# A change to a kernel

A Trainium2 kernel in raw Bass. Each change is traced through the code before it is run; then its result is given, and at the end why.

## The inputs

The reference program's inputs, by name, type and shape:

~~~text
L0_attn_x: float32 [8, 512, 128]
L0_attn_Wq: float32 [128, 128]
L0_attn_bq: float32 [128]
L0_attn_Wk: float32 [128, 128]
L0_attn_bk: float32 [128]
L0_attn_Wv: float32 [128, 128]
L0_attn_bv: float32 [128]
L0_attn_Wo: float32 [128, 128]
L0_attn_bo: float32 [128]
L0_ffn_W1: float32 [512, 128]
L0_ffn_b1: float32 [512]
L0_ffn_W2: float32 [128, 512]
L0_ffn_b2: float32 [128]
~~~

## The kernel

This version passes the check below.

~~~python
from contextlib import ExitStack
import numpy as np
import concourse.bass as bass
from concourse import mybir
ALU = mybir.AluOpType
ACT = mybir.ActivationFunctionType
AX_X = mybir.AxisListType.X
F32 = mybir.dt.float32
F16 = mybir.dt.float16
BF16 = mybir.dt.bfloat16
P = 128
B, S, D = 8, 512, 128
H = 16
DH = D // H
F = 512
T = S // P
FT = F // P
NST = 3
QUAD = 4
NQ = H // QUAD
LEAD = 6
PARTS = 3
ROWS = PARTS * PARTS * DH
LN_EPS = 1e-5
Q_EPS = 1e-5
SCALE = float(DH) ** -0.5
STACK_DMAS = 1 + PARTS
STACK_LANDED = 16 * STACK_DMAS
SIDE = {
    (0, 0): ("attn_T",), (0, 2): ("heads_T",),
    (1, 0): ("k",), (1, 2): ("q",),
    (2, 1): ("max_T",), (2, 2): ("ffn1_T",),
    (3, 1): ("ffn1_up", 0), (3, 2): ("ffn1_up", 1),
    (4, 0): ("ffn1_up", 2), (4, 1): ("ffn1_up", 3), (4, 2): ("heads_T",),
    (5, 0): ("ffn1_down", 0), (5, 1): ("ffn1_down", 1), (5, 2): ("ffn1_down", 2),
    (6, 0): ("ffn1_down", 3), (6, 1): ("max_T",), (6, 2): ("out_T",),
    (7, 0): ("v",), (7, 2): ("out",),
    (8, 2): ("heads_T",),
    (9, 2): ("ffn2_T",),
    (10, 1): ("max_T",), (10, 2): ("ffn2_up", 0),
    (11, 0): ("ffn2_up", 1), (11, 1): ("ffn2_up", 2), (11, 2): ("ffn2_up", 3),
    (12, 0): ("ffn2_down", 0), (12, 1): ("ffn2_down", 1), (12, 2): ("heads_T",),
    (13, 0): ("ffn2_down", 2), (13, 1): ("ffn2_down", 3),
    (14, 1): ("max_T",),
}
BANK = {"attn_T": 0, "ffn1_T": 0, "ffn2_T": 0, "heads_T": 0, "out_T": 0, "k": 1, "q": 0, "v": 0, "out": 1, "max_T": 0,
        "ffn1_up": None, "ffn2_up": None, "ffn1_down": 1, "ffn2_down": 1}
LN = {
    (0, 0): ("stats", "ffn1"), (1, 1): ("apply", "ffn1"),
    (7, 1): ("stats", "attn"), (10, 0): ("apply", "attn"),
    (8, 0): ("stats", "ffn2"), (9, 1): ("apply", "ffn2"),
}
class Phase:
    def __init__(self, i, core=True, next_max=True, ffn1=True, proj=True, post=True):
        self.i, self.core, self.next_max, self.ffn1, self.proj, self.post = i, core, next_max, ffn1, proj, post
    def batch(self, kind):
        return self.i + {"ffn1": 2, "proj": 1, "post": -1}[kind]
    def side(self, step, slot):
        found = SIDE.get((step, slot))
        if found is None:
            return None
        name, arg = found[0], found[1] if len(found) > 1 else 0
        if name == "max_T":
            quad = self.i * NQ + (step // QUAD + 1)
            on = self.core and (step < H - QUAD or self.next_max)
            return (name, arg, quad) if on else None
        if name == "heads_T":
            quad = self.i * NQ + step // QUAD - 2
            on = self.post if step < 2 * QUAD else self.core
            return (name, (step // QUAD - 2) % NQ, quad) if on else None
        kind = {"ffn1": "ffn1", "ffn2": "post", "out": "post"}.get(name.split("_")[0], "proj")
        on = {"ffn1": self.ffn1, "proj": self.proj, "post": self.post}[kind]
        return (name, arg, self.batch(kind)) if on else None
    def ln(self, step, slot):
        found = LN.get((step, slot))
        if found is None:
            return None
        what, which = found
        kind = {"ffn1": "ffn1", "attn": "ffn1", "ffn2": "post"}[which]
        on = {"ffn1": self.ffn1, "post": self.post}[kind]
        return (what, which, self.batch(kind)) if on else None
    def last_side(self, bank):
        found = [self.side(s, c) for s in range(H) for c in range(3)]
        return [x for x in found if x and bank_of(x) == bank][-1]
PROLOGUE = ([("ffn1_T", 0, 0)] + [("ffn1_up", n, 0) for n in range(FT)] + [("ffn1_down", n, 0) for n in range(T)]
            + [("attn_T", 0, 0), ("k", 0, 0), ("q", 0, 0), ("v", 0, 0)]
            + [("ffn1_T", 0, 1)] + [("ffn1_up", n, 1) for n in range(FT)] + [("ffn1_down", n, 1) for n in range(T)])
FIRST = dict(post=False)
BEFORE_LAST = dict(ffn1=False)
LAST = dict(next_max=False, ffn1=False, proj=False)
DRAIN = dict(core=False, next_max=False, ffn1=False, proj=False)
LOOP = (1, B - 2)
def bank_of(use):
    bank = BANK[use[0]]
    return 1 - use[1] % 2 if bank is None else bank
def wait(engine, semaphore, value):
    if not isinstance(value, int) or value > 0:
        engine.wait_ge(semaphore, value)
def phases(loop):
    yield Phase(0, **FIRST)
    with loop(*LOOP) as i:
        yield Phase(i)
    yield Phase(B - 2, **BEFORE_LAST)
    yield Phase(B - 1, **LAST)
    yield Phase(B, **DRAIN)
def macaron_layer(nc, x, wq, bq, wk, bk, wv, bv, wo, bo, w1, b1, w2, b2, ident, rope_cos, rope_sin, out):
    with ExitStack() as ctx:
        def sb(name, shape, dt=F32):
            return ctx.enter_context(nc.sbuf_tensor(name, shape, dt))
        def psum(name, shape, dt=F32):
            return ctx.enter_context(nc.psum_tensor(name, shape, dt))
        def sem(name):
            return ctx.enter_context(nc.semaphore(name))
        resid = sb("resid", [P, B * T, D])
        probs = sb("probs", [P, 2 * QUAD, T, S])
        q_stack = sb("q_stack", [P, H, S], BF16)
        k_stack = sb("k_stack", [P, H, S], BF16)
        v_heads = sb("v_heads", [P, T, H, 32])
        v_next = sb("v_next", [P, T, D])
        hidden = sb("hidden", [P, FT, S])
        w1_raw = sb("w1_raw", [P, F])
        w2_raw = sb("w2_raw", [P, FT, D])
        w1_q = sb("w1_q", [P, F], F16)
        w2_q = sb("w2_q", [P, FT, D])
        w_proj = sb("w_proj", [P, 4, D])
        b1_col = sb("b1_col", [P, FT])
        bqk_col = sb("bqk_col", [P, 2])
        rows = sb("rows", [P, 3, D])
        b2_half = sb("b2_half", [P, 1, D])
        ident_f = sb("ident_f", [P, P])
        ident_b = sb("ident_b", [P, P], BF16)
        ones_f = sb("ones_f", [P, P])
        cos_t = sb("cos_t", [P, S])
        sin_t = sb("sin_t", [P, S])
        abs_sum = sb("abs_sum", [P, 2])
        thr = sb("thr", [P, 3, 2])
        is_low = sb("is_low", [P, F])
        is_high = sb("is_high", [P, F])
        minus_half = sb("minus_half", [P, T])
        normed = {n: sb(f"normed_{n}", [P, T, D]) for n in ("ffn1", "attn", "ffn2")}
        stats = {n: sb(f"stats_{n}", [P, T, 6]) for n in normed}
        mean_var = {n: sb(f"mean_var_{n}", [P, T, 2]) for n in normed}
        var_eps = {n: sb(f"var_eps_{n}", [P, T]) for n in normed}
        rstd = {n: sb(f"rstd_{n}", [P, T]) for n in normed}
        xb = {n: sb(f"xb_{n}", [P, T, D]) for n in ("ffn1", "out", "ffn2")}
        x_hi = sb("x_hi", [P, S], F16)
        x_lo = sb("x_lo", [P, S], F16)
        x_T = sb("x_T", [P, S])
        qk = {n: sb(f"{n}_32", [P, S]) for n in "qk"}
        qk_swap = {n: sb(f"{n}_swap", [P, S]) for n in "qk"}
        qk_parts = {n: sb(f"{n}_parts", [P, PARTS, S], BF16) for n in "qk"}
        rope_a = sb("rope_a", [P, S])
        rope_b = sb("rope_b", [P, S])
        maxima = sb("maxima", [P, QUAD * T])
        max_rest = sb("max_rest", [P, QUAD * T])
        max_rest2 = sb("max_rest2", [P, QUAD * T])
        max_parts = sb("max_parts", [P, PARTS, QUAD * T], BF16)
        max_T = sb("max_T", [PARTS * QUAD * T, P], BF16)
        heads = sb("heads", [P, S])
        sums_inv = sb("sums_inv", [P, T, QUAD])
        attn_out = sb("attn_out", [P, T, H, DH])
        attn_T = sb("attn_T", [P, S])
        scores_T = psum("scores_T", [P, NST, S])
        scores = psum("scores", [P, 2, S])
        heads_acc = psum("heads_acc", [P, S])
        side = psum("side", [P, 2, S])
        scratch = {n: nc.dram_tensor(f"{n}_scratch", [DH, PARTS, H, S], BF16, kind="Internal").ap() for n in "qk"}
        s_x0 = sem("x0_landed")
        s_x = sem("x_landed")
        s_ident = sem("ident_landed")
        s_w1 = sem("w1_landed")
        s_w2 = sem("w2_landed")
        s_const = sem("consts_landed")
        s_minus_half = sem("minus_half_set")
        s_ones = sem("ones_set")
        s_k_fill = sem("k_stack_filled")
        s_v_fill = sem("v_heads_filled_with_constants")
        s_b2 = sem("b2_landed")
        s_b2h = sem("b2_half_ready")
        s_ident_b = sem("ident_b_ready")
        s_abs = sem("abs_sum_ready")
        s_gamma = sem("gamma_in_psum")
        s_thr = sem("thresholds_done")
        s_wq = sem("weights_quantised")
        s_stats = {n: sem(f"stats_done_{n}") for n in normed}
        s_var = {n: sem(f"var_ready_{n}") for n in normed}
        s_vareps = {n: sem(f"var_eps_ready_{n}") for n in normed}
        s_rstd = {n: sem(f"rstd_ready_{n}") for n in normed}
        s_normed = {n: sem(f"normed_{n}_ready") for n in normed}
        s_xb = {n: sem(f"xb_{n}_ready") for n in xb}
        s_T = {n: sem(f"normed_T_{n}_in_psum") for n in normed}
        s_hi = {n: sem(f"x_hi_{n}_ready") for n in ("ffn1", "ffn2")}
        s_lo = {n: sem(f"x_lo_{n}_ready") for n in ("ffn1", "ffn2")}
        s_up = {n: sem(f"up_{n}_in_psum") for n in ("ffn1", "ffn2")}
        s_hid = {n: sem(f"hidden_{n}_ready") for n in ("ffn1", "ffn2")}
        s_down = {n: sem(f"down_{n}_in_psum") for n in ("ffn1", "ffn2")}
        s_x1 = sem("x1_ready")
        s_x2 = sem("x2_ready")
        s_y = sem("y_ready")
        s_xT = sem("x_T_ready")
        s_qk_psum = {n: sem(f"{n}_in_psum") for n in "qk"}
        s_qk = {n: sem(f"{n}_32_ready") for n in "qk"}
        s_swap = {n: sem(f"{n}_swap_landed") for n in "qk"}
        s_rope = {n: sem(f"{n}_rope_steps") for n in "qk"}
        s_scratch = {n: sem(f"{n}_scratch_landed") for n in "qk"}
        s_stack = sem("stack_landed")
        s_v_psum = sem("v_in_psum")
        s_v_next = sem("v_next_ready")
        s_v_heads = sem("v_heads_filled")
        s_scores = sem("scores_in_psum")
        s_max = sem("maxima_done")
        s_split = sem("max_split_steps")
        s_maxT_psum = sem("max_T_in_psum")
        s_maxT = sem("max_T_ready")
        s_maxrow = sem("max_rows_landed")
        s_scoresT = sem("scores_T_in_psum")
        s_exp = sem("probs_ready")
        s_pv = sem("heads_acc_done")
        s_heads = sem("heads_ready")
        s_headsT = sem("heads_T_in_psum")
        s_inv = sem("sums_inv_ready")
        s_attn = sem("attn_out_ready")
        s_outT_psum = sem("attn_T_in_psum")
        s_outT = sem("attn_T_ready")
        s_out_psum = sem("out_in_psum")
        s_stored = sem("y_stored")
        s_gate = {n: sem(f"gate_{n}") for n in ("sp", "pe", "dve", "pool")}
        def alone(engine, name, semaphore, value):
            if not isinstance(value, int) or value > 0:
                engine.wait_ge(semaphore, value)
                if not isinstance(value, int):
                    engine.sem_inc(s_gate[name])
        CONST_DMAS = 11
        SPLIT_STEPS = 5
        ROPE_STEPS = 7
        def side_read(name, arg, index):
            if name == "max_T":
                return s_maxT, index + 1
            if name == "heads_T":
                return s_attn, index + 1
            if name in ("q", "k"):
                return s_qk[name], index + 1
            if name in ("ffn1_up", "ffn2_up"):
                return s_hid[name[:4]], index * FT + (arg + 1)
            if name in ("ffn1_T", "ffn2_T"):
                return s_lo[name[:4]], index + 1
            return {"attn_T": s_xT, "v": s_v_next, "out_T": s_outT, "out": s_x2,
                    "ffn1_down": s_x1, "ffn2_down": s_y}[name], index + 1
        block = ctx.enter_context(nc.Block())
        def batch_rows(j):
            return resid[:, bass.ds(j * T, T), :]
        def tile_rows(j, t):
            return resid[:, bass.ds(j * T + t, 1), :].rearrange("p o d -> p (o d)")
        @block.sync
        def _(sp):
            sp.dma_start(resid[:, 0:T, :], x[0].rearrange("(p t) d -> p t d", t=T)).then_inc(s_x0, 16)
            sp.dma_start(w1_raw[:], w1).then_inc(s_w1, 16)
            sp.dma_start(w2_raw[:], w2.rearrange("(n p) d -> p n d", p=P)).then_inc(s_w2, 16)
            sp.dma_start(ident_f[:], ident).then_inc(s_ident, 16)
            sp.dma_start(rows[:, 2, :], b2.partition_broadcast(P)).then_inc(s_b2, 16)
            for n, w in enumerate((wq, wk, wv, wo)):
                sp.dma_start(w_proj[:, n, :], w).then_inc(s_const, 16)
            sp.dma_start(b1_col[:], b1).then_inc(s_const, 16)
            for n, b in enumerate((bq, bk)):
                sp.dma_start(bqk_col[:, n:n + 1], b).then_inc(s_const, 16)
            for n, b in enumerate((bv, bo)):
                sp.dma_start(rows[:, n, :], b.partition_broadcast(P)).then_inc(s_const, 16)
            sp.dma_start(cos_t[:], rope_cos).then_inc(s_const, 16)
            sp.dma_start(sin_t[:], rope_sin).then_inc(s_const, 16)
            for j in range(1, B):
                sp.dma_start(resid[:, j * T:(j + 1) * T, :], x[j].rearrange("(p t) d -> p t d", t=T)).then_inc(s_x, 16)
            def swap(n, j):
                sp.wait_ge(s_qk[n], j + 1)
                sp.dma_start(qk_swap[n][0:P:2, :], qk[n][1:P:2, :]).then_inc(s_swap[n], 16)
                sp.dma_start(qk_swap[n][1:P:2, :], qk[n][0:P:2, :]).then_inc(s_swap[n], 16)
            def to_scratch(n, j):
                alone(sp, "sp", s_rope[n], (j + 1) * ROPE_STEPS)
                wait(sp, s_stack, j * (NQ * STACK_LANDED))
                sp.dma_start(scratch[n].rearrange("d c h t -> h d c t"), qk_parts[n][:]).then_inc(s_scratch[n], 16)
            def stack(j, g):
                hs = slice(g * QUAD, (g + 1) * QUAD)
                alone(sp, "sp", s_scratch["k"], (j + 1) * 16)
                alone(sp, "sp", s_scratch["q"], (j + 1) * 16)
                alone(sp, "sp", s_scoresT, j * (H * T) + T * (QUAD * (g + 1) - H))
                wait(sp, s_stack, (j * NQ + g) * STACK_LANDED)
                src = scratch["q"][:, :, hs, :].rearrange("d c h t -> (d c) (h t)")
                src = bass.AP(src.tensor, src.offset, [[0, PARTS]] + [list(y) for y in src.ap])
                sp.dma_start(q_stack[0:ROWS, hs, :].rearrange("p h t -> p (h t)"), src).then_inc(s_stack, 16)
                for a in range(PARTS):
                    src = scratch["k"][:, a, hs, :].rearrange("d h t -> d (h t)")
                    src = bass.AP(src.tensor, src.offset, [list(src.ap[0]), [0, PARTS], list(src.ap[1])])
                    rows_a = slice(a * DH * PARTS, (a + 1) * DH * PARTS)
                    sp.dma_start(k_stack[rows_a, hs, :].rearrange("p h t -> p (h t)"), src).then_inc(s_stack, 16)
            def max_row(i, g):
                alone(sp, "sp", s_maxT, i * NQ + (g + 1))
                wait(sp, s_maxrow, (i * NQ + g) * 16)
                sp.dma_start(q_stack[ROWS:ROWS + PARTS, g * QUAD:(g + 1) * QUAD, :], max_T[:]).then_inc(s_maxrow, 16)
            sp.wait_ge(s_k_fill, 1)
            swap("k", 0)
            swap("q", 0)
            to_scratch("k", 0)
            to_scratch("q", 0)
            for g in range(NQ):
                stack(0, g)
            max_row(0, 0)
            for ph in phases(sp.Fori):
                i = ph.i
                if ph.proj:
                    swap("k", i + 1)
                    swap("q", i + 1)
                if ph.core:
                    max_row(i, 1)
                    max_row(i, 2)
                if ph.proj:
                    to_scratch("k", i + 1)
                    to_scratch("q", i + 1)
                    stack(i + 1, 0)
                    stack(i + 1, 1)
                if ph.core:
                    max_row(i, 3)
                if ph.proj:
                    stack(i + 1, 2)
                if ph.next_max:
                    max_row(i + 1, 0)
                if ph.post:
                    alone(sp, "sp", s_y, i)
                    sp.dma_start(out[bass.ds(i - 1, 1)].rearrange("b (p t) d -> p (b t) d", t=T),
                                 batch_rows(i - 1)).then_inc(s_stored, 16)
                if ph.proj:
                    stack(i + 1, 3)
            sp.wait_ge(s_stored, 16 * B)
        @block.tensor
        def _(pe):
            def scores_of(i, s, tiles):
                if s % QUAD == 0 and 0 in tiles:
                    pe.wait_ge(s_stack, (i * NQ + (s // QUAD + 1)) * STACK_LANDED)
                for t in tiles:
                    wait(pe, s_max, (i * H + s) * T + (t - 1))
                    pe.matmul(scores[:, t % 2, :], q_stack[0:ROWS, s, t * P:(t + 1) * P], k_stack[0:ROWS, s, :],
                              start=True, stop=True).then_inc(s_scores, 1)
            def scores_T_of(i, s, t):
                n = s * T + t
                if s % QUAD == 0 and t == 0:
                    pe.wait_ge(s_maxrow, (i * NQ + (s // QUAD + 1)) * 16)
                wait(pe, s_exp, i * (H * T) + (n if n == 0 else n - NST + 1))
                pe.matmul(scores_T[:, n % NST, :], k_stack[0:ROWS + PARTS, s, t * P:(t + 1) * P],
                          q_stack[0:ROWS + PARTS, s, :], start=True, stop=True).then_inc(s_scoresT, 1)
            def values(quad, g, kt):
                if kt == 0:
                    pe.wait_ge(s_exp, (quad + 1) * (T * QUAD))
                    pe.wait_ge(s_v_heads, quad + 1)
                    wait(pe, s_heads, quad)
                for j in range(QUAD):
                    mm = pe.matmul(heads_acc[32 * j:32 * j + 32, :], v_heads[:, kt, g * QUAD + j, :],
                                   probs[:, (g % 2) * QUAD + j, kt, :], start=(kt == 0), stop=(kt == T - 1))
                if kt == T - 1:
                    mm.then_inc(s_pv, 1)
            last = [None, None]
            def side_work(use):
                if use is None:
                    return
                name, arg, index = use
                b = bank_of(use)
                if last[b] is not None and not (name.endswith("_down") and arg):
                    pe.wait_ge(*side_read(*last[b]))
                last[b] = use
                which = name.split("_")[0]
                if name == "max_T":
                    alone(pe, "pe", s_split, (index + 1) * SPLIT_STEPS)
                    pe.transpose(side[:, b, :].bitcast(BF16)[0:PARTS * QUAD * T, 0:P], max_parts[:].rearrange("p c n -> p (c n)"),
                                 ident_b[:]).then_inc(s_maxT_psum, 1)
                elif name == "heads_T":
                    pe.wait_ge(s_heads, index + 1)
                    for t in range(T):
                        mm = pe.transpose(side[:, b, t * P:(t + 1) * P], heads[:, t * P:(t + 1) * P], ident_f[:])
                    mm.then_inc(s_headsT, 1)
                elif name == "out_T":
                    pe.wait_ge(s_attn, (index + 1) * NQ)
                    for t in range(T):
                        mm = pe.transpose(side[:, b, t * P:(t + 1) * P],
                                          attn_out[:, t, :, :].rearrange("p h d -> p (h d)"), ident_f[:])
                    mm.then_inc(s_outT_psum, 1)
                elif name in ("ffn1_T", "attn_T", "ffn2_T"):
                    pe.wait_ge(s_normed[which], (index + 1) * T)
                    for t in range(T):
                        mm = pe.transpose(side[:, b, t * P:(t + 1) * P], normed[which][:, t, :], ident_f[:])
                    mm.then_inc(s_T[which], 1)
                elif name in ("q", "k"):
                    pe.wait_ge(s_xT, index + 1)
                    pe.matmul(side[:, b, :], w_proj[:, "qk".index(name), :], x_T[:], start=True,
                              stop=True).then_inc(s_qk_psum[name], 1)
                elif name in ("v", "out"):
                    lhs, w = (x_T, 2) if name == "v" else (attn_T, 3)
                    pe.wait_ge(s_xT if name == "v" else s_outT, index + 1)
                    for t in range(T):
                        mm = pe.matmul(side[:, b, t * P:(t + 1) * P], lhs[:, t * P:(t + 1) * P], w_proj[:, w, :],
                                       start=True, stop=True)
                    mm.then_inc(s_v_psum if name == "v" else s_out_psum, 1)
                elif name.endswith("_up"):
                    pe.wait_ge(s_lo[which], index + 1)
                    for n, part in enumerate((x_hi, x_lo)):
                        mm = pe.matmul(side[:, b, :], w1_q[:, arg * P:(arg + 1) * P], part[:], start=(n == 0), stop=(n == 1))
                    mm.then_inc(s_up[which], 1)
                elif name.endswith("_down"):
                    if arg == 0:
                        pe.wait_ge(s_hid[which], (index + 1) * FT)
                    for n in range(FT):
                        mm = pe.matmul(side[:, b, arg * P:(arg + 1) * P], hidden[:, n, arg * P:(arg + 1) * P],
                                       w2_q[:, n, :], start=(n == 0), stop=(n == FT - 1))
                    if arg == T - 1:
                        mm.then_inc(s_down[which], 1)
            pe.wait_ge(s_abs, 2)
            pe.wait_ge(s_ones, 1)
            pe.matmul(side[:, 0, 0:2], ones_f[:], abs_sum[:], start=True, stop=True).then_inc(s_gamma, 1)
            pe.wait_ge(s_thr, 1)
            pe.wait_ge(s_wq, 2)
            pe.wait_ge(s_ident_b, 1)
            pe.wait_ge(s_ident, 16)
            pe.wait_ge(s_const, 16 * CONST_DMAS)
            for use in PROLOGUE:
                side_work(use)
            for s in range(LEAD):
                scores_of(0, s, (0, 1, 2, 3))
                if s == QUAD:
                    side_work(("max_T", 0, 0))
            for ph in phases(pe.Fori):
                i = ph.i
                if not isinstance(i, int) or i > 0:
                    last[:] = [Phase(i - 1, **(LAST if ph.i is B else {})).last_side(b) for b in range(2)]
                for s in range(H):
                    ahead = ph.core and (s < H - LEAD or ph.next_max)
                    ia, sa = (i, s + LEAD) if s < H - LEAD else (i + 1, s + LEAD - H)
                    def scores_pair(t):
                        if ph.core:
                            scores_T_of(i, s, t)
                        if ahead:
                            scores_of(ia, sa, (t,))
                    scores_pair(0)
                    if ph.core:
                        scores_T_of(i, s, 1)
                    side_work(ph.side(s, 0))
                    if ahead:
                        scores_of(ia, sa, (1,))
                    scores_pair(2)
                    side_work(ph.side(s, 1))
                    scores_pair(3)
                    if ph.post if s < QUAD else ph.core:
                        values(i * NQ + (s // QUAD - 1), (s // QUAD - 1) % NQ, s % QUAD)
                    side_work(ph.side(s, 2))
        @block.scalar
        def _(act):
            def side_part(use):
                if use is None:
                    return
                name, arg, index = use
                b = bank_of(use)
                which = name.split("_")[0]
                if name == "max_T":
                    act.wait_ge(s_maxT_psum, index + 1)
                    wait(act, s_maxrow, index * 16)
                    act.activation(max_T[:], side[:, b, :].bitcast(BF16)[0:PARTS * QUAD * T, 0:P], ACT.Copy).then_inc(s_maxT, 1)
                elif name == "attn_T":
                    act.wait_ge(s_T["attn"], index + 1)
                    act.activation(x_T[:], side[:, b, :], ACT.Copy).then_inc(s_xT, 1)
                elif name in ("ffn1_T", "ffn2_T"):
                    act.wait_ge(s_T[which], index + 1)
                    act.activation(x_hi[:], side[:, b, :], ACT.Copy).then_inc(s_hi[which], 1)
                elif name in ("q", "k"):
                    act.wait_ge(s_qk_psum[name], index + 1)
                    wait(act, s_rope[name], index * ROPE_STEPS)
                    n = "qk".index(name)
                    act.activation(qk[name][:], side[:, b, :], ACT.Identity, bias=bqk_col[:, n:n + 1]).then_inc(s_qk[name], 1)
                elif name.endswith("_up"):
                    act.wait_ge(s_up[which], index * FT + (arg + 1))
                    act.activation(hidden[:, arg, :], side[:, b, :], ACT.Relu, bias=b1_col[:, arg:arg + 1]).then_inc(s_hid[which], 1)
                elif name == "out_T":
                    act.wait_ge(s_outT_psum, index + 1)
                    act.activation(attn_T[:], side[:, b, :], ACT.Copy).then_inc(s_outT, 1)
            def exps(i, s, t):
                n = s * T + t
                if s % QUAD == 0 and t == 0:
                    wait(act, s_pv, i * NQ + (s // QUAD - 1))
                act.wait_ge(s_scoresT, i * (H * T) + (n + 1))
                act.activation(probs[:, s % (2 * QUAD), t, :], scores_T[:, n % NST, :], ACT.Exp,
                               scale=SCALE).then_inc(s_exp, 1)
            def take_heads(quad):
                act.wait_ge(s_pv, quad + 1)
                wait(act, s_headsT, quad)
                act.activation(heads[:], heads_acc[:], ACT.Copy).then_inc(s_heads, 1)
            act.wait_ge(s_w1, 16)
            act.activation(hidden[:, 0, :], w1_raw[:], ACT.Abs, accum_out=abs_sum[:, 0:1]).then_inc(s_abs, 1)
            act.wait_ge(s_w2, 16)
            act.activation(hidden[:, 1, :], w2_raw[:].rearrange("p n d -> p (n d)"), ACT.Abs,
                           accum_out=abs_sum[:, 1:2]).then_inc(s_abs, 1)
            act.wait_ge(s_const, 16 * CONST_DMAS)
            for use in PROLOGUE:
                side_part(use)
            side_part(("max_T", 0, 0))
            for ph in phases(act.Fori):
                i = ph.i
                for s in range(H):
                    if ph.core:
                        exps(i, s, 0)
                    if s % QUAD == 0 and (ph.post if s < 2 * QUAD else ph.core):
                        take_heads(i * NQ + (s // QUAD - 2))
                    if ph.core:
                        exps(i, s, 1)
                    side_part(ph.side(s, 0))
                    if ph.core:
                        exps(i, s, 2)
                    side_part(ph.side(s, 1))
                    if ph.core:
                        exps(i, s, 3)
                    side_part(ph.side(s, 2))
        @block.vector
        def _(dve):
            def ln_stats(n, j):
                if n == "ffn1":
                    dve.wait_ge(*((s_x0, 16) if isinstance(j, int) and j == 0 else (s_x, 16 * (B - 1))))
                else:
                    alone(dve, "dve", s_x1 if n == "attn" else s_x2, j + 1)
                for t in range(T):
                    dve.bn_stats(stats[n][:, t, :], tile_rows(j, t)).then_inc(s_stats[n], 1)
                alone(dve, "dve", s_stats[n], (j + 1) * T)
                for t in range(T):
                    dve.bn_aggr(mean_var[n][:, t, :], stats[n][:, t, :]).then_inc(s_var[n], 1)
            def ln_apply(n, j):
                dve.wait_ge(s_rstd[n], j + 1)
                dve.wait_ge(s_var[n], (j + 1) * T)
                wait(dve, s_T[n], j)
                for t in range(T):
                    dve.tensor_scalar(normed[n][:, t, :], tile_rows(j, t), mean_var[n][:, t, 0:1],
                                      rstd[n][:, t:t + 1], ALU.subtract, ALU.mult).then_inc(s_normed[n], 1)
            def norm(use):
                if use is not None:
                    what, n, j = use
                    (ln_stats if what == "stats" else ln_apply)(n, j)
            def max_of(i, s, tiles):
                for t in tiles:
                    dve.wait_ge(s_scores, (i * H + s) * T + (t + 1))
                    if s % QUAD == 0 and t == 0:
                        wait(dve, s_split, (i * NQ + s // QUAD) * SPLIT_STEPS)
                    c = (s % QUAD) * T + t
                    dve.tensor_reduce(maxima[:, c:c + 1], scores[:, t % 2, :], AX_X, ALU.max).then_inc(s_max, 1)
            def split_max(quad):
                n = quad * SPLIT_STEPS
                dve.wait_ge(s_max, (quad + 1) * (QUAD * T))
                wait(dve, s_maxT_psum, quad)
                dve.tensor_copy(max_parts[:, 0, :], maxima[:]).then_inc(s_split, 1)
                dve.wait_ge(s_split, n + 1)
                dve.tensor_tensor(max_rest[:], maxima[:], max_parts[:, 0, :], ALU.subtract).then_inc(s_split, 1)
                dve.wait_ge(s_split, n + 2)
                dve.tensor_copy(max_parts[:, 1, :], max_rest[:]).then_inc(s_split, 1)
                dve.wait_ge(s_split, n + 3)
                dve.tensor_tensor(max_rest2[:], max_rest[:], max_parts[:, 1, :], ALU.subtract).then_inc(s_split, 1)
                dve.wait_ge(s_split, n + 4)
                dve.tensor_copy(max_parts[:, 2, :], max_rest2[:]).then_inc(s_split, 1)
            def side_part(use):
                if use is None:
                    return
                name, arg, index = use
                b = bank_of(use)
                which = name.split("_")[0]
                if name == "heads_T":
                    per_head = side[:, b, :].rearrange("p (t j c) -> p t j c", t=T, j=QUAD)
                    g = arg
                    dve.wait_ge(s_headsT, index + 1)
                    dve.reciprocal(sums_inv[:], per_head[:, :, :, DH]).then_inc(s_inv, 1)
                    dve.wait_ge(s_inv, index + 1)
                    dve.tensor_tensor(attn_out[:, :, g * QUAD:(g + 1) * QUAD, :], per_head[:, :, :, 0:DH],
                                      sums_inv[:].unsqueeze(3).to_broadcast([P, T, QUAD, DH]),
                                      ALU.mult).then_inc(s_attn, 1)
                elif name in ("ffn1_T", "ffn2_T"):
                    dve.wait_ge(s_hi[which], index + 1)
                    dve.tensor_tensor(x_lo[:], side[:, b, :], x_hi[:], ALU.subtract).then_inc(s_lo[which], 1)
                elif name == "v":
                    dve.wait_ge(s_v_psum, index + 1)
                    wait(dve, s_v_heads, index * NQ)
                    dve.tensor_tensor(v_next[:], side[:, b, :].rearrange("p (t d) -> p t d", t=T), rows[:, 0:1, :].to_broadcast([P, T, D]),
                                      ALU.add).then_inc(s_v_next, 1)
                elif name == "out":
                    dve.wait_ge(s_out_psum, index + 1)
                    dve.wait_ge(s_xb["out"], index + 1)
                    dve.tensor_tensor(batch_rows(index), side[:, b, :].rearrange("p (t d) -> p t d", t=T), xb["out"][:], ALU.add).then_inc(s_x2, 1)
                elif name.endswith("_down") and arg == T - 1:
                    dve.wait_ge(s_down[which], index + 1)
                    dve.wait_ge(s_xb[which], index + 1)
                    dve.tensor_tensor(batch_rows(index), side[:, b, :].rearrange("p (t d) -> p t d", t=T), xb[which][:], ALU.add)\
                       .then_inc(s_x1 if which == "ffn1" else s_y, 1)
            dve.memset(ones_f[:], 1.0).then_inc(s_ones, 1)
            dve.memset(minus_half[:], -0.5).then_inc(s_minus_half, 1)
            norm(("stats", "ffn1", 0))
            dve.memset(k_stack[64:96, :, :], -1.0).then_inc(s_k_fill, 1)
            dve.wait_ge(s_ident, 16)
            dve.tensor_copy(ident_b[:], ident_f[:]).then_inc(s_ident_b, 1)
            dve.wait_ge(s_b2, 16)
            dve.tensor_scalar(b2_half[:], rows[:, 2:3, :], 0.5, None, ALU.mult).then_inc(s_b2h, 1)
            norm(("apply", "ffn1", 0))
            dve.wait_ge(s_gamma, 1)
            dve.tensor_scalar(thr[:, 0, :], side[:, 0, 0:2], 1.0 / (F * D), Q_EPS, ALU.mult, ALU.add).then_inc(s_thr, 1)
            dve.wait_ge(s_thr, 1)
            dve.tensor_scalar(thr[:, 1, :], thr[:, 0, :], 0.5, None, ALU.mult).then_inc(s_thr, 1)
            dve.tensor_scalar(thr[:, 2, :], thr[:, 0, :], -0.5, None, ALU.mult).then_inc(s_thr, 1)
            dve.wait_ge(s_thr, 3)
            dve.tensor_scalar(is_low[:], w1_raw[:], thr[:, 2, 0:1], None, ALU.is_lt).then_inc(s_thr, 1)
            dve.wait_ge(s_thr, 4)
            dve.scalar_tensor_tensor(out=w1_q[:], in0=w1_raw[:], scalar=thr[:, 1, 0:1], in1=is_low[:],
                                     op0=ALU.is_gt, op1=ALU.subtract).then_inc(s_wq, 1)
            dve.wait_ge(s_wq, 1)
            w2_flat = w2_raw[:].rearrange("p n d -> p (n d)")
            dve.tensor_scalar(is_low[:], w2_flat, thr[:, 2, 1:2], 0.5, ALU.is_lt, ALU.mult).then_inc(s_thr, 1)
            dve.tensor_scalar(is_high[:], w2_flat, thr[:, 1, 1:2], 0.5, ALU.is_gt, ALU.mult).then_inc(s_thr, 1)
            dve.wait_ge(s_thr, 6)
            dve.tensor_tensor(w2_q[:].rearrange("p n d -> p (n d)"), is_high[:], is_low[:], ALU.subtract).then_inc(s_wq, 1)
            dve.wait_ge(s_const, 16 * CONST_DMAS)
            dve.memset(v_heads[:], 0.0).then_inc(s_v_fill, 1)
            dve.wait_ge(s_v_fill, 1)
            dve.memset(v_heads[:, :, :, DH], 1.0).then_inc(s_v_fill, 1)
            for use in PROLOGUE:
                side_part(use)
                if use[0] == "ffn1_down" and use[1] == T - 1:
                    norm(("stats", "attn", use[2]))
                    norm(("apply", "attn", use[2]))
                    if use[2] == 0:
                        norm(("stats", "ffn1", 1))
                        norm(("apply", "ffn1", 1))
            for s in range(LEAD):
                max_of(0, s, (0, 1, 2, 3))
                if s == QUAD - 1:
                    split_max(0)
            for ph in phases(dve.Fori):
                i = ph.i
                for s in range(H):
                    ahead = ph.core and (s < H - LEAD or ph.next_max)
                    ia, sa = (i, s + LEAD) if s < H - LEAD else (i + 1, s + LEAD - H)
                    if ahead:
                        max_of(ia, sa, (0,))
                    side_part(ph.side(s, 0))
                    norm(ph.ln(s, 0))
                    if ahead:
                        max_of(ia, sa, (1, 2))
                    side_part(ph.side(s, 1))
                    norm(ph.ln(s, 1))
                    if ahead:
                        max_of(ia, sa, (3,))
                        if sa % QUAD == QUAD - 1:
                            split_max(ia * NQ + sa // QUAD)
                    side_part(ph.side(s, 2))
                    norm(ph.ln(s, 2))
        @block.gpsimd
        def _(pool):
            def inv_std(n, j):
                pool.wait_ge(s_var[n], (j + 1) * T)
                alone(pool, "pool", s_normed[n], j * T)
                pool.tensor_scalar(var_eps[n][:], mean_var[n][:, :, 1], LN_EPS, None, ALU.add).then_inc(s_vareps[n], 1)
                pool.wait_ge(s_vareps[n], j + 1)
                pool.tensor_tensor(rstd[n][:], var_eps[n][:], minus_half[:], ALU.pow).then_inc(s_rstd[n], 1)
            def add_bias(n, j):
                ready, used, bias = {"ffn1": (None, s_x1, b2_half[:]), "out": (s_x1, s_x2, rows[:, 1:2, :]),
                                     "ffn2": (s_x2, s_y, b2_half[:])}[n]
                if ready is None:
                    pool.wait_ge(*((s_x0, 16) if isinstance(j, int) and j == 0 else (s_x, 16 * (B - 1))))
                else:
                    pool.wait_ge(ready, j + 1)
                alone(pool, "pool", used, j)
                pool.tensor_tensor(xb[n][:], batch_rows(j), bias.to_broadcast([P, T, D]), ALU.add).then_inc(s_xb[n], 1)
            def rotate(n, j):
                done = j * ROPE_STEPS
                pool.wait_ge(s_qk[n], j + 1)
                other, count = ("q", done) if n == "k" else ("k", done + ROPE_STEPS)
                wait(pool, s_rope[other], count)
                pool.tensor_tensor(rope_a[:], qk[n][:], cos_t[:], ALU.mult).then_inc(s_rope[n], 1)
                pool.wait_ge(s_swap[n], (j + 1) * 32)
                pool.tensor_tensor(rope_b[:], qk_swap[n][:], sin_t[:], ALU.mult).then_inc(s_rope[n], 1)
                pool.wait_ge(s_rope[n], done + 2)
                pool.tensor_tensor(rope_a[:], rope_a[:], rope_b[:], ALU.add).then_inc(s_rope[n], 1)
                pool.wait_ge(s_rope[n], done + 3)
                alone(pool, "pool", s_scratch[n], j * 16)
                pool.tensor_scalar(qk_parts[n][:, 0, :], rope_a[:], 1.0, 0.0, ALU.mult, ALU.add).then_inc(s_rope[n], 1)
                pool.wait_ge(s_rope[n], done + 4)
                pool.tensor_tensor(rope_b[:], rope_a[:], qk_parts[n][:, 0, :], ALU.subtract).then_inc(s_rope[n], 1)
                alone(pool, "pool", s_rope[n], done + 5)
                pool.tensor_scalar(qk_parts[n][:, 1, :], rope_b[:], 1.0, 0.0, ALU.mult, ALU.add).then_inc(s_rope[n], 1)
                pool.wait_ge(s_rope[n], done + 6)
                pool.tensor_tensor(qk_parts[n][:, 2, :], rope_b[:], qk_parts[n][:, 1, :], ALU.subtract).then_inc(s_rope[n], 1)
            def fill_values(j, g):
                pool.wait_ge(s_v_next, j + 1)
                alone(pool, "pool", s_pv, j * NQ + (g + 1 - NQ))
                pool.tensor_scalar(v_heads[:, :, g * QUAD:(g + 1) * QUAD, 0:DH],
                                   v_next[:].rearrange("p t (h c) -> p t h c", h=H)[:, :, g * QUAD:(g + 1) * QUAD, :],
                                   1.0, 0.0, ALU.mult, ALU.add).then_inc(s_v_heads, 1)
            pool.wait_ge(s_minus_half, 1)
            inv_std("ffn1", 0)
            pool.wait_ge(s_b2h, 1)
            add_bias("ffn1", 0)
            inv_std("attn", 0)
            inv_std("ffn1", 1)
            add_bias("ffn1", 1)
            pool.wait_ge(s_const, 16 * CONST_DMAS)
            rotate("k", 0)
            rotate("q", 0)
            pool.wait_ge(s_v_fill, 2)
            fill_values(0, 0)
            fill_values(0, 1)
            inv_std("attn", 1)
            for ph in phases(pool.Fori):
                i = ph.i
                if ph.core:
                    fill_values(i, 2)
                if ph.ffn1:
                    inv_std("ffn1", i + 2)
                    add_bias("ffn1", i + 2)
                if ph.proj:
                    rotate("k", i + 1)
                if ph.core:
                    fill_values(i, 3)
                if ph.post:
                    add_bias("out", i - 1)
                if ph.proj:
                    rotate("q", i + 1)
                if ph.ffn1:
                    inv_std("attn", i + 2)
                if ph.post:
                    inv_std("ffn2", i - 1)
                    add_bias("ffn2", i - 1)
                if ph.proj:
                    fill_values(i + 1, 0)
                    fill_values(i + 1, 1)
def kernel(**inputs):
    import concourse.bacc as bacc
    from concourse.bass_utils import run_bass_kernel_spmd
    def given(name, transpose=False):
        a = np.asarray(inputs[name])
        return np.ascontiguousarray(a.T if transpose else a)
    position = (np.arange(P)[None, :] * T + np.arange(T)[:, None]).reshape(-1).astype(np.float32)
    channel = np.arange(D) % DH
    inv_freq = (1.0 / np.float32(10000.0) ** (np.arange(0, DH, 2, dtype=np.float32) / np.float32(DH))).astype(np.float32)
    theta = (position[None, :] * inv_freq[channel // 2][:, None]).astype(np.float32)
    sign = np.where(channel % 2 == 0, -1.0, 1.0).astype(np.float32)[:, None]
    arrays = {
        "x": given("L0_attn_x"),
        "wq": given("L0_attn_Wq", True), "bq": given("L0_attn_bq").reshape(D, 1),
        "wk": given("L0_attn_Wk", True), "bk": given("L0_attn_bk").reshape(D, 1),
        "wv": given("L0_attn_Wv", True), "bv": given("L0_attn_bv"),
        "wo": given("L0_attn_Wo", True), "bo": given("L0_attn_bo"),
        "w1": given("L0_ffn_W1", True), "b1": np.ascontiguousarray(given("L0_ffn_b1").reshape(FT, P).T),
        "w2": given("L0_ffn_W2", True), "b2": given("L0_ffn_b2"),
        "ident": np.eye(P, dtype=np.float32),
        "rope_cos": np.cos(theta), "rope_sin": sign * np.sin(theta),
    }
    nc = bacc.Bacc("TRN2", target_bir_lowering=False, num_devices=1)
    args = [nc.dram_tensor(f"in_{n}", a.shape, mybir.dt.from_np(a.dtype), kind="ExternalInput").ap()
            for n, a in arrays.items()]
    out = nc.dram_tensor("out_y", (B, S, D), F32, kind="ExternalOutput").ap()
    macaron_layer(nc, *args, out)
    r = run_bass_kernel_spmd(nc, [{f"in_{n}": a for n, a in arrays.items()}], core_ids=[0])
    return r.results[0]["out_y"]
~~~

## The check

Each version is built for the chip and then run in the instruction-level simulator with its race detector on. The run must end, and the outputs must be finite and agree with the reference within bounds. A version can fail by a data race, a semaphore race, a deadlock, NaN or inf, wrong values, a read of memory that it has not written, or a refusal by the build. The simulator fills memory that was never written with NaN and refuses most reads of bytes that still belong to an earlier tile.

## Change 1, to the kernel above

~~~diff
--- before.py
+++ after.py
@@ -15,10 +15,11 @@
 F = 512
 T = S // P
 FT = F // P
-NST = 3
+NST = 2
+NSC = 3
 QUAD = 4
 NQ = H // QUAD
-LEAD = 6
+LEAD = 7
 PARTS = 3
 ROWS = PARTS * PARTS * DH
 LN_EPS = 1e-5
@@ -27,28 +28,27 @@
 STACK_DMAS = 1 + PARTS
 STACK_LANDED = 16 * STACK_DMAS
 SIDE = {
-    (0, 0): ("attn_T",), (0, 2): ("heads_T",),
-    (1, 0): ("k",), (1, 2): ("q",),
-    (2, 1): ("max_T",), (2, 2): ("ffn1_T",),
-    (3, 1): ("ffn1_up", 0), (3, 2): ("ffn1_up", 1),
-    (4, 0): ("ffn1_up", 2), (4, 1): ("ffn1_up", 3), (4, 2): ("heads_T",),
-    (5, 0): ("ffn1_down", 0), (5, 1): ("ffn1_down", 1), (5, 2): ("ffn1_down", 2),
-    (6, 0): ("ffn1_down", 3), (6, 1): ("max_T",), (6, 2): ("out_T",),
-    (7, 0): ("v",), (7, 2): ("out",),
-    (8, 2): ("heads_T",),
-    (9, 2): ("ffn2_T",),
-    (10, 1): ("max_T",), (10, 2): ("ffn2_up", 0),
-    (11, 0): ("ffn2_up", 1), (11, 1): ("ffn2_up", 2), (11, 2): ("ffn2_up", 3),
-    (12, 0): ("ffn2_down", 0), (12, 1): ("ffn2_down", 1), (12, 2): ("heads_T",),
-    (13, 0): ("ffn2_down", 2), (13, 1): ("ffn2_down", 3),
-    (14, 1): ("max_T",),
+    (0, 0): ("attn_T", 0, 0), (0, 2): ("heads_T", 0, 1),
+    (1, 0): ("k", 0, 0), (1, 1): ("max_T", 0, 1),
+    (2, 0): ("ffn1_T", 0, 1), (2, 2): ("q", 0, 0),
+    (3, 1): ("ffn1_up", 0, 1), (3, 2): ("ffn1_up", 1, 0),
+    (4, 0): ("ffn1_up", 2, 1), (4, 1): ("ffn1_up", 3, 0), (4, 2): ("heads_T", 0, 1),
+    (5, 0): ("ffn1_down", 0, 0), (5, 1): ("max_T", 0, 1),
+    (6, 0): ("ffn1_down", 1, 0), (6, 1): ("out_T", 0, 1),
+    (7, 0): ("ffn1_down", 2, 0), (7, 1): ("out", 0, 1),
+    (8, 0): ("ffn1_down", 3, 0), (8, 2): ("heads_T", 0, 1),
+    (9, 1): ("max_T", 0, 1), (9, 2): ("ffn2_T", 0, 0),
+    (10, 1): ("ffn2_up", 0, 1), (10, 2): ("ffn2_up", 1, 0),
+    (11, 0): ("ffn2_up", 2, 1), (11, 1): ("ffn2_up", 3, 0),
+    (12, 0): ("ffn2_down", 0, 0), (12, 2): ("heads_T", 0, 1),
+    (13, 0): ("ffn2_down", 1, 0), (13, 1): ("max_T", 0, 1),
+    (14, 0): ("ffn2_down", 2, 0), (14, 2): ("ffn2_down", 3, 0),
+    (15, 1): ("v", 0, 0),
 }
-BANK = {"attn_T": 0, "ffn1_T": 0, "ffn2_T": 0, "heads_T": 0, "out_T": 0, "k": 1, "q": 0, "v": 0, "out": 1, "max_T": 0,
-        "ffn1_up": None, "ffn2_up": None, "ffn1_down": 1, "ffn2_down": 1}
 LN = {
-    (0, 0): ("stats", "ffn1"), (1, 1): ("apply", "ffn1"),
-    (7, 1): ("stats", "attn"), (10, 0): ("apply", "attn"),
-    (8, 0): ("stats", "ffn2"), (9, 1): ("apply", "ffn2"),
+    (0, 1): ("stats", "ffn1"), (1, 2): ("apply", "ffn1"),
+    (7, 2): ("stats", "ffn2"), (9, 0): ("apply", "ffn2"),
+    (11, 0): ("stats", "attn"), (14, 1): ("apply", "attn"),
 }
 class Phase:
     def __init__(self, i, core=True, next_max=True, ffn1=True, proj=True, post=True):
@@ -59,18 +59,18 @@
         found = SIDE.get((step, slot))
         if found is None:
             return None
-        name, arg = found[0], found[1] if len(found) > 1 else 0
+        name, arg, bank = found
         if name == "max_T":
             quad = self.i * NQ + (step // QUAD + 1)
             on = self.core and (step < H - QUAD or self.next_max)
-            return (name, arg, quad) if on else None
+            return (name, arg, quad, bank) if on else None
         if name == "heads_T":
             quad = self.i * NQ + step // QUAD - 2
             on = self.post if step < 2 * QUAD else self.core
-            return (name, (step // QUAD - 2) % NQ, quad) if on else None
+            return (name, (step // QUAD - 2) % NQ, quad, bank) if on else None
         kind = {"ffn1": "ffn1", "ffn2": "post", "out": "post"}.get(name.split("_")[0], "proj")
         on = {"ffn1": self.ffn1, "proj": self.proj, "post": self.post}[kind]
-        return (name, arg, self.batch(kind)) if on else None
+        return (name, arg, self.batch(kind), bank) if on else None
     def ln(self, step, slot):
         found = LN.get((step, slot))
         if found is None:
@@ -81,18 +81,16 @@
         return (what, which, self.batch(kind)) if on else None
     def last_side(self, bank):
         found = [self.side(s, c) for s in range(H) for c in range(3)]
-        return [x for x in found if x and bank_of(x) == bank][-1]
-PROLOGUE = ([("ffn1_T", 0, 0)] + [("ffn1_up", n, 0) for n in range(FT)] + [("ffn1_down", n, 0) for n in range(T)]
-            + [("attn_T", 0, 0), ("k", 0, 0), ("q", 0, 0), ("v", 0, 0)]
-            + [("ffn1_T", 0, 1)] + [("ffn1_up", n, 1) for n in range(FT)] + [("ffn1_down", n, 1) for n in range(T)])
+        return [x for x in found if x and x[3] == bank][-1]
+def first_ffn(j):
+    return ([("ffn1_T", 0, j, 0)] + [("ffn1_up", n, j, 1 - n % 2) for n in range(FT)]
+            + [("ffn1_down", n, j, 1) for n in range(T)])
+PROLOGUE = (first_ffn(0) + [("attn_T", 0, 0, 0), ("k", 0, 0, 1), ("q", 0, 0, 0), ("v", 0, 0, 1)] + first_ffn(1))
 FIRST = dict(post=False)
 BEFORE_LAST = dict(ffn1=False)
 LAST = dict(next_max=False, ffn1=False, proj=False)
 DRAIN = dict(core=False, next_max=False, ffn1=False, proj=False)
 LOOP = (1, B - 2)
-def bank_of(use):
-    bank = BANK[use[0]]
-    return 1 - use[1] % 2 if bank is None else bank
 def wait(engine, semaphore, value):
     if not isinstance(value, int) or value > 0:
         engine.wait_ge(semaphore, value)
@@ -161,7 +159,7 @@
         attn_out = sb("attn_out", [P, T, H, DH])
         attn_T = sb("attn_T", [P, S])
         scores_T = psum("scores_T", [P, NST, S])
-        scores = psum("scores", [P, 2, S])
+        scores = psum("scores", [P, NSC, S])
         heads_acc = psum("heads_acc", [P, S])
         side = psum("side", [P, 2, S])
         scratch = {n: nc.dram_tensor(f"{n}_scratch", [DH, PARTS, H, S], BF16, kind="Internal").ap() for n in "qk"}
@@ -233,7 +231,7 @@
         CONST_DMAS = 11
         SPLIT_STEPS = 5
         ROPE_STEPS = 7
-        def side_read(name, arg, index):
+        def side_read(name, arg, index, bank):
             if name == "max_T":
                 return s_maxT, index + 1
             if name == "heads_T":
@@ -247,6 +245,10 @@
             return {"attn_T": s_xT, "v": s_v_next, "out_T": s_outT, "out": s_x2,
                     "ffn1_down": s_x1, "ffn2_down": s_y}[name], index + 1
         block = ctx.enter_context(nc.Block())
+        def bank_used(n, banks):
+            if n >= banks:
+                return n - banks + 1
+            return max(m for m in range(H * T) if m % banks == n) + 1 - H * T
         def batch_rows(j):
             return resid[:, bass.ds(j * T, T), :]
         def tile_rows(j, t):
@@ -335,14 +337,15 @@
                 if s % QUAD == 0 and 0 in tiles:
                     pe.wait_ge(s_stack, (i * NQ + (s // QUAD + 1)) * STACK_LANDED)
                 for t in tiles:
-                    wait(pe, s_max, (i * H + s) * T + (t - 1))
-                    pe.matmul(scores[:, t % 2, :], q_stack[0:ROWS, s, t * P:(t + 1) * P], k_stack[0:ROWS, s, :],
+                    n = s * T + t
+                    wait(pe, s_max, i * (H * T) + bank_used(n, NSC))
+                    pe.matmul(scores[:, n % NSC, :], q_stack[0:ROWS, s, t * P:(t + 1) * P], k_stack[0:ROWS, s, :],
                               start=True, stop=True).then_inc(s_scores, 1)
             def scores_T_of(i, s, t):
                 n = s * T + t
                 if s % QUAD == 0 and t == 0:
                     pe.wait_ge(s_maxrow, (i * NQ + (s // QUAD + 1)) * 16)
-                wait(pe, s_exp, i * (H * T) + (n if n == 0 else n - NST + 1))
+                wait(pe, s_exp, i * (H * T) + bank_used(n, NST))
                 pe.matmul(scores_T[:, n % NST, :], k_stack[0:ROWS + PARTS, s, t * P:(t + 1) * P],
                           q_stack[0:ROWS + PARTS, s, :], start=True, stop=True).then_inc(s_scoresT, 1)
             def values(quad, g, kt):
@@ -359,8 +362,7 @@
             def side_work(use):
                 if use is None:
                     return
-                name, arg, index = use
-                b = bank_of(use)
+                name, arg, index, b = use
                 if last[b] is not None and not (name.endswith("_down") and arg):
                     pe.wait_ge(*side_read(*last[b]))
                 last[b] = use
@@ -422,7 +424,7 @@
             for s in range(LEAD):
                 scores_of(0, s, (0, 1, 2, 3))
                 if s == QUAD:
-                    side_work(("max_T", 0, 0))
+                    side_work(("max_T", 0, 0, 0))
             for ph in phases(pe.Fori):
                 i = ph.i
                 if not isinstance(i, int) or i > 0:
@@ -441,19 +443,21 @@
                     side_work(ph.side(s, 0))
                     if ahead:
                         scores_of(ia, sa, (1,))
-                    scores_pair(2)
+                    if ph.post if s < QUAD else ph.core:
+                        values(i * NQ + (s // QUAD - 1), (s // QUAD - 1) % NQ, s % QUAD)
+                    if ahead:
+                        scores_of(ia, sa, (2,))
+                    if ph.core:
+                        scores_T_of(i, s, 2)
                     side_work(ph.side(s, 1))
                     scores_pair(3)
-                    if ph.post if s < QUAD else ph.core:
-                        values(i * NQ + (s // QUAD - 1), (s // QUAD - 1) % NQ, s % QUAD)
                     side_work(ph.side(s, 2))
         @block.scalar
         def _(act):
             def side_part(use):
                 if use is None:
                     return
-                name, arg, index = use
-                b = bank_of(use)
+                name, arg, index, b = use
                 which = name.split("_")[0]
                 if name == "max_T":
                     act.wait_ge(s_maxT_psum, index + 1)
@@ -495,7 +499,7 @@
             act.wait_ge(s_const, 16 * CONST_DMAS)
             for use in PROLOGUE:
                 side_part(use)
-            side_part(("max_T", 0, 0))
+            side_part(("max_T", 0, 0, 0))
             for ph in phases(act.Fori):
                 i = ph.i
                 for s in range(H):
@@ -541,7 +545,7 @@
                     if s % QUAD == 0 and t == 0:
                         wait(dve, s_split, (i * NQ + s // QUAD) * SPLIT_STEPS)
                     c = (s % QUAD) * T + t
-                    dve.tensor_reduce(maxima[:, c:c + 1], scores[:, t % 2, :], AX_X, ALU.max).then_inc(s_max, 1)
+                    dve.tensor_reduce(maxima[:, c:c + 1], scores[:, (s * T + t) % NSC, :], AX_X, ALU.max).then_inc(s_max, 1)
             def split_max(quad):
                 n = quad * SPLIT_STEPS
                 dve.wait_ge(s_max, (quad + 1) * (QUAD * T))
@@ -558,8 +562,7 @@
             def side_part(use):
                 if use is None:
                     return
-                name, arg, index = use
-                b = bank_of(use)
+                name, arg, index, b = use
                 which = name.split("_")[0]
                 if name == "heads_T":
                     per_head = side[:, b, :].rearrange("p (t j c) -> p t j c", t=T, j=QUAD)
@@ -718,11 +721,11 @@
                     add_bias("out", i - 1)
                 if ph.proj:
                     rotate("q", i + 1)
-                if ph.ffn1:
-                    inv_std("attn", i + 2)
                 if ph.post:
                     inv_std("ffn2", i - 1)
                     add_bias("ffn2", i - 1)
+                if ph.ffn1:
+                    inv_std("attn", i + 2)
                 if ph.proj:
                     fill_values(i + 1, 0)
                     fill_values(i + 1, 1)
~~~

### Trace

1. Hunks in order, without judgement.
 - Constants: `NST` 3→2, new `NSC = 3`, `LEAD` 6→7.
 - `SIDE` now carries a bank per entry, and many slots move. `BANK` and `bank_of` go. `LN` slots move.
 - `Phase.side`, `last_side` and `PROLOGUE` use 4-tuples.
 - PSUM `scores` becomes `[P, NSC, S]`, and `scores_T` shrinks through `NST`.
 - `side_read` gains `bank`; `bank_used` is new.
 - `scores_of` and `scores_T_of` take new wait counts and banks. `max_of` reads the new bank.
 - PE order: `values` moves ahead of tile 2, and tile 2's scores precede its scores_T.
 - Pool: `inv_std("attn", i + 2)` moves after the ffn2 pair.

2. Space and names. PSUM holds `scores_T` 2 + `scores` 3 + `heads_acc` 1 + `side` 2 = 8 banks of 2 KiB, which is exactly the eight that the Trainium skill's PSUM page gives. SBUF is untouched. The PE, ACT and DVE unpackings all became `name, arg, index, b = use`; `side_read(*last[b])` takes four values; `last_side` tests `x[3]`. No `bank_of` remains. The prologue's `use[0..2]` in DVE is still valid.

3. Does `bank_used` hold when 64 tiles do not divide by 3? For n=0, the largest m with m%3==0 is 63, giving 63+1-64 = 0, so batch i waits s_max ≥ 64i: tile 63 of the previous batch was in bank 0 and is counted. n=1: m=61, giving -2. n=2: m=62, giving -1. n=3 gives 1; n=63 gives 61, and tile 60 is the earlier user of bank 0. For `NST`=2: n=0 gives -1, n=1 gives 0, n=2 gives 1. Batch 0 values ≤0 are skipped by `wait`. DVE reads `(s * T + t) % NSC`, the same bank. Closed.

4. Can three score banks and LEAD 7 lock PE and DVE? At step s, PE's tiles 0, 1, 2 of sa need the maxima of (sa-1, 1), (sa-1, 2), (sa-1, 3), all issued by DVE in step s-1 between side parts whose PE work is already issued. Tile 3 needs (sa, 0), which follows DVE's slot 2 of step s-1. PE's slot 1 follows its tile 2, and DVE's slot 1 follows maxima 1 and 2, so the orders agree. No cycle.

5. Can two score_T banks lock PE and ACT? `scores_T_of(s,2)` waits for exp(s,0); `scores_T_of(s,3)` for exp(s,1); (s+1,0) for exp(s,2); (s+1,1) for exp(s,3). ACT reaches exp(s,2) after slot 0 and exp(s,3) after slot 1, both issued on PE before those waits. Slot 2 comes after exp(s,3). Closed.

6. The moved `values`. At s=4, quad 4i: it waits s_exp ≥ 16(4i+1), all of steps 0–3, and s_heads ≥ 4i. ACT's `take_heads(4i-1)` follows exp(s,0), whose scores_T is PE's first work in the step, and needs s_pv ≥ 4i from step 3. The probs slots are reused only after `wait(act, s_pv, i * NQ + (s // QUAD - 1))`, which covers quad q-2. Drain step 0: `values(31)` needs heads 31, from `take_heads(30)` in the same step. Closed.

7. Maxima pipeline. DVE splits quad 1 at step 0 (sa=7), quad 2 at step 4, quad 3 at step 8, next quad 0 at step 12. max_T sits at (1,1), (5,1), (9,1), (13,1), each after its split. The next split's `wait(dve, s_maxT_psum, quad)` is met by the earlier max_T. ACT at (13,1) needs s_maxrow ≥ 16(4i+4), from `max_row(i,3)`. SP passes stack(i+1,0) and stack(i+1,1) first, which need s_scoresT 64i+16 and 64i+32, steps 3 and 7. No cycle. The prologue runs seven heads, splits quad 0 after head 3, and issues max_T after head 4.

8. Do earlier scores outrun the stack DMAs into deadlock? `scores_of(i+1,0)` now comes at step 9 and needs stack(i+1,0). SP before it needs q (2,2), max_T (1,1) and (5,1), both rotations, and s_scoresT 64i+16. Rotation q follows `fill_values(i,3)`, needing s_pv 4i (step 3). All precede step 9. Head 4 at step 13 needs stack 1 (step 7); head 8 at next step 1 needs stack 2 (step 11); head 12 at next step 5 needs stack 3, behind the store that waits s_y from (14,2). Reuse of rows is still held by s_scoresT, and scores of a head precede its scores_T on PE. Closed.

9. Side banks. Bank 0: attn_T, k, q, up1, up3, ffn1_down 0–3 at (5,0), (6,0), (7,0), (8,0), ffn2_T, up1, up3, ffn2_down 0–3, v. Bank 1: heads_T, max_T, ffn1_T, up0, up2, heads_T, max_T, out_T, out, heads_T, max_T, up0, up2, heads_T, max_T. The exemption `not (name.endswith("_down") and arg)` skips a wait only if nothing enters bank 0 inside a down run, and nothing does. Every other use waits for the last reader; ffn1_T's reader is s_lo, after s_hi. Each down group completes before the next `start`, so clearing has_written bits loses nothing.

10. Phase boundaries. After phase 0 the last uses are v and max_T (13,1), as `Phase(i-1).last_side` gives for i=1. After B-2, the same. For the drain, `LAST` gives bank 0 ffn2_down 3 (s_y) and bank 1 heads_T (12,2) (s_attn), which are the real last uses. Entering phase 0, `last` holds the prologue's max_T on bank 0 and down on bank 1.

11. Buffers between uses. x_T is read by v at (15,1) and rewritten after the next attn_T, whose s_T increment comes from a later PE instruction; the Trainium skill's TensorE page says matmuls complete in program order. hidden and x_hi/x_lo are protected the same way by s_up and s_T. v_next waits s_v_heads 4(i+1), from fill(i,3). attn_out group 0 is rewritten at (8,2), after out_T at (6,1). heads_T (4,2) supplies s_attn 4i for out_T.

12. LN and pool. ffn2 stats at (7,2) follow out at (7,1) with a wait on s_x2; apply (9,0) needs the pool's ffn2 rstd, which now precedes the attn one. attn stats (11,0) follow x1 at (8,0); apply (14,1) needs `inv_std("attn")`, behind `add_bias("ffn2", i-1)`, whose waits s_x2 ≥ i and s_y ≥ i-1 are met. The old pool order would have made ffn2 wait behind attn stats; the move fits. v (15,1) then frees fill(i+1,0). No cycle.

13. One new operand form: max_T on bank 1 takes `side[:, b, :].bitcast(BF16)` at a nonzero offset. PE and ACT use the same expression, aligned to a bank. The Trainium skill does not say how that view is built; nothing printed makes it illegal.

14. Forecast: a pass. The riskiest new access is the three-bank scores write across a batch edge, closed by `wait(pe, s_max, i * (H * T) + bank_used(n, NSC))`. The remaining doubt is a wait cycle missed in the reordered schedule, and the bitcast view.

Verdict before the run: it passes the check (chance of passing: 86 in 100).

### Result

The version passed the check.

## Why change 1 passed

A near version deadlocked:

~~~text
DeadlockException: Deadlock detected!
simulate(): machine quiescent with 14 timeline(s) still parked — deadlock:
  Core 0: DVE waits for PL, PL waits for DVE.
  The program has branches, so an instruction said to be still to come may never run.
  Core 0: DVE is stuck at I-4293 (EventSemaphore, just before kernel.py:536): rstd_ready_ffn2 (Sem128) is 0 and must be >= 1. PL I-5183 (TensorTensor, kernel.py:660) would add 1, but comes 5 instructions after I-5174, where PL is stuck; 3 more instructions would add to it.
[cut]
~~~

From that version to this one (the hunks that bear on the fault; one other is left out):

~~~diff
--- before.py
+++ after.py
@@ -30,24 +30,24 @@
 SIDE = {
     (0, 0): ("attn_T", 0, 0), (0, 2): ("heads_T", 0, 1),
-    (1, 0): ("k", 0, 0),
-    (2, 0): ("ffn1_T", 0, 1), (2, 1): ("max_T", 0, 0), (2, 2): ("q", 0, 0),
+    (1, 0): ("k", 0, 0), (1, 1): ("max_T", 0, 1),
+    (2, 0): ("ffn1_T", 0, 1), (2, 2): ("q", 0, 0),
     (3, 1): ("ffn1_up", 0, 1), (3, 2): ("ffn1_up", 1, 0),
     (4, 0): ("ffn1_up", 2, 1), (4, 1): ("ffn1_up", 3, 0), (4, 2): ("heads_T", 0, 1),
-    (5, 0): ("ffn1_down", 0, 0), (5, 2): ("out_T", 0, 1),
-    (6, 0): ("ffn1_down", 1, 0), (6, 1): ("max_T", 0, 1), (6, 2): ("out", 0, 1),
-    (7, 0): ("ffn1_down", 2, 0),
+    (5, 0): ("ffn1_down", 0, 0), (5, 1): ("max_T", 0, 1),
+    (6, 0): ("ffn1_down", 1, 0), (6, 1): ("out_T", 0, 1),
+    (7, 0): ("ffn1_down", 2, 0), (7, 1): ("out", 0, 1),
     (8, 0): ("ffn1_down", 3, 0), (8, 2): ("heads_T", 0, 1),
-    (9, 0): ("ffn2_T", 0, 0), (9, 2): ("ffn2_up", 0, 1),
-    (10, 0): ("ffn2_up", 1, 0), (10, 1): ("max_T", 0, 1), (10, 2): ("ffn2_up", 2, 0),
-    (11, 0): ("ffn2_up", 3, 1), (11, 2): ("ffn2_down", 0, 0),
-    (12, 0): ("ffn2_down", 1, 0), (12, 2): ("heads_T", 0, 1),
-    (13, 0): ("ffn2_down", 2, 0),
-    (14, 0): ("ffn2_down", 3, 0), (14, 1): ("max_T", 0, 1),
-    (15, 0): ("v", 0, 0),
+    (9, 1): ("max_T", 0, 1), (9, 2): ("ffn2_T", 0, 0),
+    (10, 1): ("ffn2_up", 0, 1), (10, 2): ("ffn2_up", 1, 0),
+    (11, 0): ("ffn2_up", 2, 1), (11, 1): ("ffn2_up", 3, 0),
+    (12, 0): ("ffn2_down", 0, 0), (12, 2): ("heads_T", 0, 1),
+    (13, 0): ("ffn2_down", 1, 0), (13, 1): ("max_T", 0, 1),
+    (14, 0): ("ffn2_down", 2, 0), (14, 2): ("ffn2_down", 3, 0),
+    (15, 1): ("v", 0, 0),
 }
 LN = {
-    (0, 1): ("stats", "ffn1"), (1, 1): ("apply", "ffn1"),
-    (7, 1): ("stats", "ffn2"), (8, 1): ("apply", "ffn2"),
-    (9, 1): ("stats", "attn"), (12, 1): ("apply", "attn"),
+    (0, 1): ("stats", "ffn1"), (1, 2): ("apply", "ffn1"),
+    (7, 2): ("stats", "ffn2"), (9, 0): ("apply", "ffn2"),
+    (11, 0): ("stats", "attn"), (14, 1): ("apply", "attn"),
 }
 class Phase:
@@ -722,9 +722,9 @@
                 if ph.proj:
                     rotate("q", i + 1)
-                if ph.ffn1:
-                    inv_std("attn", i + 2)
                 if ph.post:
                     inv_std("ffn2", i - 1)
                     add_bias("ffn2", i - 1)
+                if ph.ffn1:
+                    inv_std("attn", i + 2)
                 if ph.proj:
                     fill_values(i + 1, 0)
~~~

The break that the near version shows was the Pool queue against the DVE queue. DVE runs the ffn2 norm first: `(7, 2): ("stats", "ffn2")`, `(9, 0): ("apply", "ffn2")`, and only then `(11, 0): ("stats", "attn")`. `ln_apply` waits on `s_rstd["ffn2"]`, which Pool's `inv_std` raises; `inv_std("attn", i + 2)` waits on `s_var["attn"]`, which the attn stats raise. The passing version therefore issues `inv_std("ffn2", i - 1)` before `inv_std("attn", i + 2)`.

The near version had the same DVE order, with ffn2 apply at (8, 1) and attn stats at (9, 1), but Pool took attn first. Pool waited for stats that DVE reaches only after the apply, and the apply waited for Pool. The message fits: `rstd_ready_ffn2 (Sem128) is 0 and must be >= 1`, so j = 0 and i = 1, the first loop trip, with the raising `TensorTensor` 5 instructions beyond Pool's stop. Pool's own wait is cut, so `s_var["attn"]` is the likely one.

In the first kernel Pool's attn-first order was safe because DVE took `(7, 1): ("stats", "attn")` before ffn2's `(8, 0)` and `(9, 1)`. The rule comes from the code: of two in-order queues, neither may wait for work that the other reaches only after a wait for the first's own later work.

On a chip. No chip run of this version is shown, and a pass in the simulator leaves that open.

The trace in hindsight. The forecast was right. Step 12 decided it: it put ffn2's apply at (9,0) and attn stats at (11,0), and said "The old pool order would have made ffn2 wait behind attn stats". The near version's deadlock bears that out. Step 14 ranked the three-bank scores edge as riskiest; neither printed run shows that place failing, and `bank_used` does give s_max ≥ 64i for n = 0. Recounted, one statement is inexact: step 4's list of needed maxima holds only inside a batch. At sa = 0, `bank_used` makes tiles 0, 1 and 2 need (15,3), (15,1) and (15,2) of the batch before, as step 3's own numbers give; DVE issues those in the step before too, so step 4's conclusion stands. Step 13 left the bitcast view at bank 1 open; the pass shows that the build and the simulator accept it. The other doubt, a missed wait cycle, is settled for the simulated run.

To carry over. When norm steps are moved between slots on one in-order queue, check that the queue supplying their results takes the same items in the same order; here DVE's ffn2 apply before attn stats needed Pool's ffn2 `inv_std` before attn's.
